# A change to a kernel

A Trainium2 kernel in raw Bass. Each change is traced through the code before it is run; then its result is given, and at the end why.

## The inputs

From the reference program:

~~~python
kernel_name = 'mk_adaln_d1_jaxref_r8_c0910b'
_drawn_inputs = setup_inputs
def setup_inputs(seed: int=0):
    np.random.seed(seed)
    _w = jnp.asarray
    def _L0_attn_setup():
        import jax, jax.numpy as jnp
        import numpy as np
        NUM_HEADS = 16
        BASE = 10000.0
        def _rope(t, cos_t, sin_t):
            k_max = t.shape[-1] // 2
            tr = t.reshape(*t.shape[:-1], k_max, 2)
            x0, x1 = (tr[..., 0], tr[..., 1])
            out = jnp.stack([cos_t * x0 - sin_t * x1, sin_t * x0 + cos_t * x1], axis=-1)
            return out.reshape(t.shape)
        key = jax.random.key(seed)
        ks = jax.random.split(key, 5)
        b, n, c = (4, 512, 128)
        return {'x': jax.random.normal(ks[0], (b, n, c), jnp.float32), 'W_qk': jax.random.normal(ks[1], (2 * c, c), jnp.float32) * 0.02, 'b_qk': jax.random.normal(ks[2], (2 * c,), jnp.float32) * 0.02, 'lepe_w': jax.random.normal(ks[3], (c, 1, 3), jnp.float32) * 0.1, 'lepe_b': jax.random.normal(ks[4], (c,), jnp.float32) * 0.02}
    _L0_attn_in = _L0_attn_setup()
    def _L0_ffn_setup():
        import jax, jax.numpy as jnp
        import numpy as np
        B, N, DIM = (2, 256, 128)
        HEADS, DIM_HEAD, EXPERTS = (8, 64, 8)
        SCALE = DIM_HEAD ** (-0.5)
        key = jax.random.key(seed)
        ks = jax.random.split(key, 6)
        dim_inner = HEADS * DIM_HEAD
        return {'x': jax.random.normal(ks[0], (B, N, DIM), jnp.float32), 'w_q': jax.random.normal(ks[1], (DIM, dim_inner), jnp.float32) * 0.02, 'w_k': jax.random.normal(ks[2], (DIM, dim_inner), jnp.float32) * 0.02, 'w_gate': jax.random.normal(ks[3], (DIM, HEADS * EXPERTS), jnp.float32) * 0.02, 'value_experts': jax.random.normal(ks[4], (EXPERTS, HEADS, DIM, DIM_HEAD), jnp.float32) * 0.02, 'output_experts': jax.random.normal(ks[5], (EXPERTS, HEADS, DIM_HEAD, DIM), jnp.float32) * 0.02}
    _L0_ffn_in = _L0_ffn_setup()
    _L0_c = _w((lambda *s: np.random.randn(*s).astype(np.float32) * 0.05)(4, 128))
    _L0_wmod = _w((lambda *s: np.random.randn(*s).astype(np.float32) * 0.05)(128, 6 * 128) * 128 ** (-0.5))
    _d = {'L0_attn_x': _L0_attn_in['x'], 'L0_attn_W_qk': _L0_attn_in['W_qk'], 'L0_attn_b_qk': _L0_attn_in['b_qk'], 'L0_attn_lepe_w': _L0_attn_in['lepe_w'], 'L0_attn_lepe_b': _L0_attn_in['lepe_b'], 'L0_ffn_w_q': _L0_ffn_in['w_q'], 'L0_ffn_w_k': _L0_ffn_in['w_k'], 'L0_ffn_w_gate': _L0_ffn_in['w_gate'], 'L0_ffn_value_experts': _L0_ffn_in['value_experts'], 'L0_ffn_output_experts': _L0_ffn_in['output_experts'], 'L0_c': _L0_c, 'L0_wmod': _L0_wmod}
    _x0 = _d['L0_attn_x']
    _d['L0_attn_x'] = jax.random.normal(jax.random.fold_in(jax.random.key(seed), 1), (4, 1024, 128), dtype=_x0.dtype)
    del _x0
    return _d
def setup_inputs(seed=0):
    import zlib
    import numpy as np
    out = dict(_drawn_inputs(seed))
    spreads = {}
    factors = {'L0_attn_W_qk': 8.0,
     'L0_attn_b_qk': 24.395,
     'L0_attn_lepe_b': 8.0,
     'L0_ffn_w_q': 8.0,
     'L0_ffn_w_k': 8.0,
     'L0_ffn_w_gate': 8.0,
     'L0_ffn_value_experts': 8.0,
     'L0_ffn_output_experts': 8.0}
    for name, (base, spread) in spreads.items():
        noise = np.random.default_rng([zlib.crc32(name.encode()), seed]).standard_normal(out[name].shape)
        drawn = base * np.exp(spread * noise) if base else spread * noise
        out[name] = jnp.asarray(drawn.astype(out[name].dtype))
    for name, factor in factors.items():
        out[name] = (out[name] * factor).astype(out[name].dtype)
    return out
~~~

## The kernel

This version passes the check below. Parts that the changes do not touch are left out, as marked.

~~~python
from contextlib import ExitStack
import numpy as np
import concourse.bass as bass
from concourse import mybir
B, N, C = 4, 1024, 128
T = N // 128
LH = 16
LD = C // LH
H, K, E = 8, 64, 8
HP = H // 2
EC = E * K // 128
SCALE = float(K) ** -0.5
EPS = 1e-5
MASKED = -1e30
SATURATED = 17.0
MOD_SA, MOD_CA, MOD_GA, MOD_SB, MOD_CB, MOD_GB = range(6)
CONSTS = {"ident": C, "rot": C, "rot_t": C, "same_head": C, "head_of": LH, "rank": E, "expert_of": EC,
          "causal": 128, "causal_t": 128, "row_of": H * 128}
KEPT = 7
CONST_AT = {n: sum(list(CONSTS.values())[:i]) for i, n in enumerate(CONSTS)}
MAX_ORDER = [4, 0, 5, 1, 6, 2, 7, 3]
KEY_ORDER = [0, 4, 1, 5, 2, 6, 3, 7]
HEAD_ORDER = [(what, n) for what, ns in (
    ("max", (0, 1)), ("values", (0, 1)), ("score", (0,)), ("values", (2,)), ("score", (1,)),
    ("max", (2, 3)), ("score", (2,)), ("values", (3,)), ("score", (3,)),
    ("max", (4, 5)), ("values", (4,)), ("score", (4, 5)),
    ("max", (6, 7)), ("values", (5,)), ("score", (6, 7)), ("row", (0,)), ("values", (6, 7)),
) for n in ns]
PROJECTED = [2, 3, 5, 7, 8, 8, 8, 8, 8]
VALUES_MAX = [(t, e) for t in (5, 6) for e in (1, 3, 5, 7)]
P_AT = [128 * (T * j - j * (j - 1) // 2) for j in range(T + 1)]
SMALL_LOADS = 10
DVE_STEPS = 48
def adaln_block(nc, x, w_qk_t, b_q, b_k, lepe_w, lepe_b, w_q, w_k, w_gate, v_exp, o_exp, c_t, w_mod, consts, out):
    f32, bf16, u32, f32r = mybir.dt.float32, mybir.dt.bfloat16, mybir.dt.uint32, mybir.dt.float32r
    ALU, ACT, AX = mybir.AluOpType, mybir.ActivationFunctionType, mybir.AxisListType
    ctx = ExitStack()
    with ctx:
        def sb(name, shape, dt=f32):
            return ctx.enter_context(nc.sbuf_tensor(name, shape, dt))
        per_batch = {}
        def sem(name, per=0):
            made = ctx.enter_context(nc.semaphore(name))
            per_batch[id(made)] = per
            return made
        def own(h):
            return slice(K * (h % 2), K * (h % 2) + K)
        def other(h):
            return own(h + 1)
        def tiles(ap, w=C):
            return ap.rearrange("p (t c) -> p t c", c=w)
        small_loaded = sem("small_loaded")
        proj_loaded = sem("proj_loaded")
        silu_exp_ready = sem("silu_exp_ready")
        silu_ready = sem("silu_ready")
        mod_ps_ready = sem("mod_ps_ready")
        setup_ready = sem("setup_ready")
        wait_carried = sem("wait_carried")
        x_loaded = sem("x_loaded", 16)
        mod_picked = sem("mod_picked", 1)
        var_ready = sem("var_ready", 2)
        rstd_ready = sem("rstd_ready", 2)
        xn_ready = sem("xn_ready", 2 * T)
        xnT_ps = sem("xnT_ps", 2)
        hT_ready = sem("hT_ready", 1)
        h2T_ready = sem("h2T_ready", 1)
        hn_ps = sem("hn_ps", 1)
        hn_ready = sem("hn_ready", 1)
        q_ps = sem("q_ps", 1)
        k_ps = sem("k_ps", 1)
        qmin_ready = sem("qmin_ready", 1)
        kmin_ready = sem("kmin_ready", 1)
        qexp_ready = sem("qexp_ready", 1)
        kexp_ready = sem("kexp_ready", 1)
        qT_ready = sem("qT_ready", 1)
        k_ready = sem("k_ready", 1)
        conv_mid = sem("conv_mid", 1)
        conv_ready = sem("conv_ready", 1)
        kv_ps = sem("kv_ps", 1)
# ... lines 80 to 103 left out
        max_ps = sem("max_ps", T * H)
        max_ready = sem("max_ready", T * H)
        maxrow_ps = sem("maxrow_ps", H)
        maxrow_ready = sem("maxrow_ready", H)
        maxrow_in = sem("maxrow_in", 16 * H)
        q_hi_ready = sem("q_hi_ready", H)
        k_hi_ready = sem("k_hi_ready", H)
# ... lines 111 to 134 left out
        def const(name, rows=128):
            at, tensor = CONST_AT[name], cst
            if at >= kept:
                at, tensor = at - kept, cst_once
            return tensor[0:rows, at:at + CONSTS[name]]
        ident = const("ident")
        wqk_sb = sb("wqk_sb", [C, 2 * C])
# ... lines 142 to 146 left out
        v_w = sb("v_w", [C, E, H * K])
        o_w = sb("o_w", [128, H * EC, C])
        cT_sb, sig_sb, silu_sb = sb("cT_sb", [C, B]), sb("sig_sb", [C, B]), sb("silu_sb", [C, B])
        mod_sb = sb("mod_sb", [C, 6, B])
        ga_row = sb("ga_row", [128, B, C])
        ident_b = sb("ident_b", [128, 128], bf16)
        causal_b, causal_tb = sb("causal_b", [128, 128], bf16), sb("causal_tb", [128, 128], bf16)
        row_of_b = sb("row_of_b", [H, H * 128], bf16)
        ones_sb = sb("ones_sb", [1, 128])
        half_sb = sb("half_sb", [128, T])
        x_sb, x1_sb = sb("x_sb", [128, T, C]), sb("x1_sb", [128, T, C])
        modb, gb_sb = sb("modb", [C, 6]), sb("gb_sb", [C, 1])
        stats, mv, ve = sb("stats", [128, T, 6]), sb("mv", [128, T, 2]), sb("ve", [128, T])
        rstd = sb("rstd", [128, T])
        p_sb = sb("p_sb", [128, 2, P_AT[T]])
        spare = p_sb[:, :, :].rearrange("p a n -> p (a n)")
        xn, att, x1_next = (tiles(spare[:, i * N:(i + 1) * N]) for i in range(3))
        conv, ke, qe, qT, kn = (spare[:, i * N:(i + 1) * N] for i in range(3, 8))
        lg, eq, mask = (spare[:, 4 * N + i * N // 2:4 * N + (i + 1) * N // 2].rearrange("p (t e) -> p t e", e=E)
                        for i in range(3))
        hT = sb("hT", [C, N + 2])
        h2T = sb("h2T", [C, N])
        selT = h2T[0:H, 0:N // 2].bitcast(bf16)
        v_sb = sb("v_sb", [128, T, H, K + 1])
        v_flat = v_sb[:, :, :, :].rearrange("p t h k -> p (t h k)")
        hn = v_flat[:, 0:T * (C + 1)].rearrange("p (t c) -> p t c", c=C + 1)
        yT, out_sb = v_flat[:, 2 * N:3 * N], tiles(v_flat[:, 3 * N:4 * N])
        o_sb = sb("o_sb", [128, T, H, K])
        qk = sb("qk", [128, 2, HP, N])
        q_hl, k_hh = sb("q_hl", [128, 3, N], f32r), sb("k_hh", [128, 3, N], f32r)
        q_hm, k_l1 = sb("q_hm", [128, 2, N], f32r), sb("k_l1", [128, 2, N], f32r)
        spread_all = qk[:, :, :, :].rearrange("p a h n -> p (a h) n")
        z, oT = spread_all[:, 0:4], spread_all[:, 4:8]
        wmod_sb, sign_sb = spread_all[:, 7, 0:6 * C], spread_all[:, 6, 0:B * C]
        cst_once = spread_all[:, 0:2, :].rearrange("p h n -> p (h n)")[:, 0:sum(CONSTS.values()) - kept]
        def wmod_view(m):
            return wmod_sb[:, m * C:(m + 1) * C]
        kv_sb, rkv_sb = sb("kv_sb", [C, C]), sb("rkv_sb", [C, C])
        kvz = sb("kvz", [C, C + LH])
        ksum = sb("ksum", [C, 1])
        den = sb("den", [128, T * LH])
        top, best, sel = sb("top", [128, T * H]), sb("best", [128, T * H]), sb("sel", [128, T * H])
        gate = sb("gate", [128, T * H])
        m8, mrow = sb("m8", [128, 2, T]), sb("mrow", [T, 2, 128], f32r)
        rden = sb("rden", [128, 2, 4])
        PS = ctx.enter_context(nc.psum_tensor("PS", [128, 8 * 512], f32))
        def bank(i, n=1):
            return PS[:, i * 512:(i + n) * 512]
        def max_slot(h, t):
            return bank(4 if h == 0 else 1, 2) if t >= 4 else bank(6 if h == 0 else 0)
        block = ctx.enter_context(nc.Block())
        class Counts:
            def __init__(self, eng, first=0):
                self.eng, self.held, self.start = eng, None, {}
                self.ahead = 0
                self.target = eng.alloc_register(f"{eng.engine.name}_target")
                for per in sorted({p for p in per_batch.values() if p}):
                    self.start[per] = eng.alloc_register(f"{eng.engine.name}_start_{per}")
                    eng.reg_mov(self.start[per], first * per)
            def __call__(self, sem, count):
                per = per_batch[id(sem)]
                count += any(sem is s for s in one_ahead.values()) + self.ahead * per
                assert count > 0
                if self.held != (per, count):
                    self.eng.reg_add(self.target, self.start[per], count)
                    self.held = (per, count)
                return self.target
            def next_batch(self):
                self.held = None
                for per, register in self.start.items():
                    self.eng.reg_add(register, register, per)
        @block.sync
        def _(sp):
            x_v = x.rearrange("b (t p) c -> b p t c", p=128)
            out_v = out.rearrange("b (t p) c -> b p t c", p=128)
            sp.dma_start(x_sb[:], x_v[0, :, :, :]).then_inc(x_loaded, 16)
            small = ((cT_sb[:], c_t), (wmod_sb, w_mod), (cst[:], consts[:, 0:kept]), (cst_once, consts[:, kept:]),
                     (wqk_sb[:], w_qk_t), (bq_sb[:], b_q), (bk_sb[:], b_k), (lw_sb[:], lepe_w), (lb_sb[:], lepe_b),
                     (wg_sb[:], w_gate))
            assert len(small) == SMALL_LOADS
            for dst, src in small:
                sp.dma_start(dst, src).then_inc(small_loaded, 16)
            for dst, src in ((wq_sb[:], w_q), (wk_sb[:], w_k), (v_w[:], v_exp), (o_w[:], o_exp)):
                sp.dma_start(dst, src).then_inc(proj_loaded, 16)
            upto = Counts(sp)
            sp.wait_ge(x1_ready, upto(x1_ready, 1))
            sp.dma_start(x_sb[:], x_v[1, :, :, :]).then_inc(x_loaded, 16)
            def batch(b, load_next):
                for h in range(H):
                    sp.wait_ge(maxrow_ready, upto(maxrow_ready, h + 1))
                    sp.dma_start(q_hm[other(h).start:other(h).start + 1, h % 2, :].bitcast(f32),
                                 mrow[:, h % 2, :].bitcast(f32)).then_inc(maxrow_in, 16)
                if load_next:
                    sp.wait_ge(x1_ready, upto(x1_ready, 2))
                    sp.dma_start(x_sb[:], x_v[b + 2, :, :, :]).then_inc(x_loaded, 16)
                sp.wait_ge(out_ready, upto(out_ready, 1))
                sp.dma_start(out_v[b, :, :, :], out_sb[:]).then_inc(out_stored, 16)
                upto.next_batch()
            with sp.Fori(0, B - 2) as b:
# ... lines 246 to 250 left out
        def _(pool):
            upto = Counts(pool)
            def deviations():
                for k in range(2):
                    pool.wait_ge(var_ready, upto(var_ready, k + 1))
                    nc.gpsimd.tensor_tensor(rstd[:], ve[:], half_sb[:], ALU.pow).then_inc(rstd_ready, 1)
            def lower_keys(h):
                if h >= 2:
                    pool.wait_ge(k_lo_ready, upto(k_lo_ready, h))
                    pool.wait_ge(score_ps, upto(score_ps, T * (h - 1)))
                else:
                    pool.wait_ge(val_ready, upto(val_ready, T if h else 6))
                pool.wait_ge(k_hi_ready, upto(k_hi_ready, h + 1))
                nc.gpsimd.tensor_tensor(k_l1[own(h), h % 2, :], qk[own(h), 1, h // 2, :],
                                        k_hh[own(h), h % 3, :].bitcast(f32), ALU.subtract).then_inc(k_lo_ready, 1)
            def keep_x1():
                pool.wait_ge(x1_ready, upto(x1_ready, 1))
                pool.sem_inc(wait_carried, 1)
                nc.gpsimd.tensor_copy(x1_sb[:], x1_next).then_inc(x1_kept, 1)
# ... lines 270 to 297 left out
        def _(act):
# ... lines 299 to 302 left out
            def modulated():
                act.wait_ge(xnT_ps, upto(xnT_ps, 1))
                act.wait_ge(mod_picked, upto(mod_picked, 1))
                nc.scalar.activation(hT[:, 1:N + 1], bank(0, 2), ACT.Identity,
                                                      scale=modb[:, MOD_CA:MOD_CA + 1],
                                                      bias=modb[:, MOD_SA:MOD_SA + 1]).then_inc(hT_ready, 1)
                act.wait_ge(hT_ready, upto(hT_ready, 1))
                nc.scalar.activation(conv[:], hT[:, 1:N + 1], ACT.Identity,
                                                      scale=lw_sb[:, 1:2], bias=lb_sb[:]).then_inc(conv_mid, 1)
            def exp_keys():
                act.wait_ge(kmin_ready, upto(kmin_ready, 1))
                nc.scalar.activation(ke, ke, ACT.Exp).then_inc(kexp_ready, 1)
            def exp_queries():
                act.wait_ge(qmin_ready, upto(qmin_ready, 1))
                nc.scalar.activation(qe, qe, ACT.Exp).then_inc(qexp_ready, 1)
            def modulated_2():
                act.wait_ge(xnT_ps, upto(xnT_ps, 2))
                nc.scalar.activation(h2T[:], bank(6, 2), ACT.Identity,
                                                       scale=modb[:, MOD_CB:MOD_CB + 1],
                                                       bias=modb[:, MOD_SB:MOD_SB + 1]).then_inc(h2T_ready, 1)
            def double(h):
                act.wait_ge(oT_ps, upto(oT_ps, h // 2 + 1))
                if h >= 4:
                    act.wait_ge(z_ready, upto(z_ready, EC * (h - 3)))
                src = bank(2, 2)[K * (h % 2):K * (h % 2 + 1)]
                nc.scalar.activation(oT[0:K, h % 4, :], src, ACT.Copy)
                nc.scalar.activation(oT[K:2 * K, h % 4, :], src, ACT.Copy).then_inc(oT_ready, 1)
            def batch(last):
                def upper_parts(h, step):
                    q, k = qk[own(h), 0, h // 2, :], qk[own(h), 1, h // 2, :]
                    if step == 0:
                        if h >= 3:
                            act.wait_ge(score_ps, upto(score_ps, T * (h - 2)))
                        nc.scalar.activation(q_hl[own(h), h % 3, :], q, ACT.Copy).then_inc(q_hi_ready, 1)
                    elif step == 1:
                        nc.scalar.activation(k_hh[own(h), h % 3, :], k, ACT.Copy).then_inc(k_hi_ready, 1)
                    else:
                        nc.scalar.activation(k_hh[other(h), h % 3, :], k, ACT.Copy).then_inc(k_hh_ready, 1)
                def projected(t):
                    act.wait_ge(proj_ps, upto(proj_ps, t + 1))
                    nc.scalar.activation(qk[:, t % 2, t // 2, :], bank(4 + 2 * (t % 2), 2),
                                         ACT.Copy).then_inc(proj_ready, 1)
# ... lines 345 to 361 left out
                for h in range(H):
                    if h >= 2:
                        act.wait_ge(av_ps, upto(av_ps, 2 * (h - 1)))
                    for n, j in enumerate(KEY_ORDER):
                        act.wait_ge(score_ps, upto(score_ps, T * h + n + 1))
                        src = bank(3, 2)[:, 128 * j:N] if j < 4 else bank(5)[:, 128 * (j - 4):512]
                        nc.scalar.activation(p_sb[:, h % 2, P_AT[j]:P_AT[j + 1]], src, ACT.Exp,
                                             scale=SCALE).then_inc(prob_ready, 1)
                        if n in (1, 3, 5) and h + 2 < H:
                            upper_parts(h + 2, n // 2)
                        if h == H - 1 and n == 1:
                            act.wait_ge(selT_ps, upto(selT_ps, 1))
                            nc.scalar.activation(selT[:], bank(0, 2)[0:H], ACT.Copy).then_inc(selT_ready, 1)
                for what in (double, 0), (double, 1), modulated, (double, 2), (double, 3), exp_keys, exp_queries, \
                        (double, 4), (double, 5), (double, 6), (double, 7), modulated_2:
                    if isinstance(what, tuple):
                        what[0](what[1])
                    elif not last:
                        upto.ahead = 1
                        what()
                        upto.ahead = 0
                act.wait_ge(z_used, upto(z_used, H * EC))
# ... lines 384 to 394 left out
        def _(dve):
# ... lines 396 to 399 left out
            def link0(ins):
                steps[0] += 1
                ins.then_inc(dve_step, 1)
                dve.wait_ge(dve_step, steps[0])
# ... lines 404 to 428 left out
            def clamp(ap, sign):
                link0(v.tensor_scalar(sign, ap, 0.0, 2.0, ALU.is_ge, ALU.mult))
                link0(v.tensor_scalar(sign, sign, -1.0, None, ALU.add))
                link0(v.tensor_tensor(ap, ap, sign, ALU.mult))
                link0(v.tensor_scalar(ap, ap, 0.25, None, ALU.max))
                link0(v.tensor_tensor(ap, ap, sign, ALU.mult))
            clamp(mod_sb[:, MOD_GB, :], sign_sb[:, 0:B])
# ... lines 436 to 441 left out
            def link(ins):
                links[0] += 1
                ins.then_inc(dve_step, 1)
                dve.wait_ge(dve_step, upto(dve_step, base + links[0] - upto.ahead * DVE_STEPS))
            def variances(src):
                for t in range(T):
                    last = v.bn_stats(stats[:, t, :], src[:, t, :])
                link(last)
                dve.sem_inc(wait_carried, 1)
                for t in range(T):
                    last = v.bn_aggr(mv[:, t, :], stats[:, t, :])
                link(last)
                v.tensor_scalar(ve[:], mv[:, :, 1], EPS, None, ALU.add).then_inc(var_ready, 1)
            def normalised(src, k):
                dve.wait_ge(rstd_ready, upto(rstd_ready, k + 1))
                for t in range(T):
                    v.tensor_scalar(xn[:, t, :], src[:, t, :], mv[:, t, 0:1], rstd[:, t:t + 1],
                                                     ALU.subtract, ALU.mult).then_inc(xn_ready, 1)
            def first_norm(nb):
                link(v.tensor_copy(modb[:], mod_sb[:, :, bass.ds(nb, 1)].rearrange("p m b -> p (m b)")))
                dve.sem_inc(mod_picked, 1)
                dve.wait_ge(x_loaded, upto(x_loaded, 16))
                variances(x_sb)
            def first_norm_2():
                normalised(x_sb, 0)
            def h_natural():
                dve.wait_ge(hn_ps, upto(hn_ps, 1))
                v.tensor_copy(hn[:, :, 0:C], tiles(bank(6, 2)))
                v.memset(hn[:, :, C:C + 1], 1.0).then_inc(hn_ready, 1)
            def keys_min():
                dve.wait_ge(k_ps, upto(k_ps, 1))
                v.tensor_scalar(ke, bank(6, 2), 0.0, None, ALU.min).then_inc(kmin_ready, 1)
            def queries_min():
                dve.wait_ge(q_ps, upto(q_ps, 1))
                v.tensor_scalar(qe, bank(6, 2), bq_sb[:], 0.0, ALU.add, ALU.min).then_inc(qmin_ready, 1)
            def keys():
                dve.wait_ge(kexp_ready, upto(kexp_ready, 1))
                v.scalar_tensor_tensor(kn, bank(6, 2), 1.0, ke, ALU.add, ALU.max).then_inc(k_ready, 1)
            def queries():
                dve.wait_ge(qexp_ready, upto(qexp_ready, 1))
                v.scalar_tensor_tensor(qT, bank(6, 2), bq1_sb[:], qe, ALU.add, ALU.max).then_inc(qT_ready, 1)
            def keys_values():
                dve.wait_ge(kv_ps, upto(kv_ps, 1))
                v.tensor_tensor(kv_sb[:], bank(6)[:, 0:C], const("same_head"), ALU.mult).then_inc(kv_ready, 1)
                link(v.tensor_copy(ksum[:], bank(6)[:, C:C + 1]))
                v.tensor_scalar(kvz[:, C:C + LH], const("head_of"), ksum[:], None, ALU.mult).then_inc(kmean_ready, 1)
            def rotated():
                dve.wait_ge(rkv_ps, upto(rkv_ps, 1))
                v.tensor_copy(rkv_sb[:], bank(7)[:, 0:C]).then_inc(rkv_ready, 1)
            def rotated_back():
                dve.wait_ge(rrkv_ps, upto(rrkv_ps, 1))
                v.tensor_copy(kvz[:, 0:C], bank(6)[:, 0:C]).then_inc(rrkv_ready, 1)
                dve.wait_ge(den_ps, upto(den_ps, 1))
                v.tensor_scalar(den[:], bank(7)[:, 0:T * LH], 1e-6, None, ALU.add).then_inc(den_ready, 1)
                dve.wait_ge(den_ready, upto(den_ready, 1))
                link(v.reciprocal(den[:], den[:]))
            def convolved():
                dve.wait_ge(conv_mid, upto(conv_mid, 1))
                link(v.scalar_tensor_tensor(conv[:], hT[:, 0:N], lw_sb[:, 0:1], conv[:], ALU.mult, ALU.add))
                v.scalar_tensor_tensor(conv[:], hT[:, 2:N + 2], lw_sb[:, 2:3], conv[:],
                                                          ALU.mult, ALU.add).then_inc(conv_ready, 1)
            def attended():
                dve.wait_ge(att_ps, upto(att_ps, 1))
                att_h = att[:].rearrange("p t (h d) -> p (t h) d", d=LD)
                v.tensor_tensor(att_h, tiles(bank(6, 2), LD), den[:].unsqueeze(2).broadcast_to([128, T * LH, LD]),
                                ALU.mult).then_inc(att_ready, 1)
            def residual():
                dve.wait_ge(conv_ps, upto(conv_ps, 1))
                link(v.tensor_tensor(att[:], att[:], tiles(bank(6, 2)), ALU.add))
            def residual_2(nb):
                link(v.tensor_tensor(att[:], att[:], ga_row[:, bass.ds(nb, 1), :].broadcast_to([128, T, C]), ALU.mult))
            def residual_3():
                v.tensor_tensor(x1_next[:], att[:], x_sb[:], ALU.add).then_inc(x1_ready, 1)
            def residual_stats():
                dve.wait_ge(x1_ready, upto(x1_ready, 1))
                variances(x1_next)
            def second_norm():
                normalised(x1_next, 1)
            def batch(b, last):
                dve.wait_ge(logit_ps, upto(logit_ps, 1))
                link(v.tensor_scalar(lg[:], tiles(bank(2), E), SATURATED, None, ALU.min))
                v.tensor_reduce(top[:], lg[:], AX.X, ALU.max).then_inc(top_ready, 1)
                dve.wait_ge(top_ready, upto(top_ready, 1))
                link(v.tensor_tensor(eq[:], lg[:], top[:].unsqueeze(2).broadcast_to([128, T * H, E]), ALU.is_equal))
                link(v.tensor_tensor(eq[:], eq[:], const("rank").unsqueeze(1).broadcast_to([128, T * H, E]), ALU.mult))
                link(v.tensor_reduce(best[:], eq[:], AX.X, ALU.max))
                v.tensor_scalar(sel[:], best[:], -1.0, float(E), ALU.mult, ALU.add)
                link(v.tensor_tensor(mask[:], eq[:], best[:].unsqueeze(2).broadcast_to([128, T * H, E]), ALU.is_equal))
                dve.wait_ge(topexp_ready, upto(topexp_ready, 1))
                link(v.tensor_scalar(gate[:], gate[:], 1.0, None, ALU.add))
                v.reciprocal(gate[:], gate[:]).then_inc(gate_ready, 1)
                def maxima(h, ns):
                    for n in ns:
                        t = MAX_ORDER[n]
                        dve.wait_ge(max_ps, upto(max_ps, T * h + n + 1))
                        v.tensor_reduce(m8[:, h % 2, t:t + 1], max_slot(h, t)[:, 0:128 * (t + 1)], AX.X, ALU.max).then_inc(max_ready, 1)
                def max_row(h):
                    dve.wait_ge(maxrow_ps, upto(maxrow_ps, h + 1))
                    if h >= 2:
                        dve.wait_ge(maxrow_in, upto(maxrow_in, 16 * (h - 1)))
                    v.tensor_scalar(mrow[:, h % 2, :], max_slot(h, 0)[0:T, 0:128], -1.0, None,
                                                         ALU.mult).then_inc(maxrow_ready, 1)
                def lower_queries(h):
                    dve.wait_ge(q_hi_ready, upto(q_hi_ready, h + 1))
                    v.tensor_tensor(q_hl[other(h), h % 3, :], qk[own(h), 0, h // 2, :],
                                    q_hl[own(h), h % 3, :].bitcast(f32), ALU.subtract).then_inc(q_lo_ready, 1)
                def upper_queries(h):
                    if h >= 2:
                        dve.wait_ge(score_ps, upto(score_ps, T * (h - 1)))
                    v.tensor_copy(q_hm[own(h), h % 2, :], q_hl[own(h), h % 3, :].bitcast(f32)).then_inc(q_hm_ready, 1)
                for t in range(T):
                    dve.wait_ge(val_first, upto(val_first, t + 1))
                    for e in range(1, E):
                        dve.wait_ge(val_ps, upto(val_ps, E * t + e + 1))
                        dve.sem_inc(wait_carried, 1)
                        pick = mask[:, t * H:(t + 1) * H, e:e + 1].bitcast(u32).broadcast_to([128, H, K])
                        v.copy_predicated(v_sb[:, t, :, 0:K], pick, tiles(bank((E * t + e) % 4), K)).then_inc(val_picked, 1)
                        if (t, e) in VALUES_MAX:
                            maxima(0, (VALUES_MAX.index((t, e)),))
                        if (t, e) == (T - 1, 4):
                            max_row(0)
                        dve.wait_ge(val_picked, upto(val_picked, (E - 1) * t + e))
                    if t == 3:
                        lower_queries(0)
                        upper_queries(0)
                    if t == 4:
                        lower_queries(1)
                v.memset(v_sb[:, :, :, K:K + 1], 1.0).then_inc(mask_ready, 1)
                def heads_out(h, half):
                    dve.wait_ge(av_ps, upto(av_ps, 2 * h + half + 1))
                    src = bank(6 + half)[:, 0:4 * (K + 1)].rearrange("p (t k) -> p t k", k=K + 1)
                    link(v.reciprocal(rden[:, half, :], src[:, :, K]))
                    g = gate[:].rearrange("p (t h) -> p t h", h=H)[:, 4 * half:4 * half + 4, h]
                    link(v.tensor_tensor(rden[:, half, :], rden[:, half, :], g, ALU.mult))
                    v.tensor_tensor(o_sb[:, 4 * half:4 * half + 4, h, :], src[:, :, 0:K],
                                                    rden[:, half, :].unsqueeze(2).broadcast_to([128, 4, K]), ALU.mult).then_inc(o_ready, 1)
                for h in range(H):
                    if h + 1 < H:
                        maxima(h + 1, range(4))
                        upper_queries(h + 1)
                        maxima(h + 1, (4, 5))
                    if h == H - 1:
                        v.tensor_copy(gb_sb[:], modb[:, MOD_GB:MOD_GB + 1]).then_inc(gb_ready, 1)
                        dve.wait_ge(gb_ready, upto(gb_ready, 1))
                        if not last:
                            upto.ahead = 1
                            first_norm(b + 1)
                            upto.ahead = 0
                    if h >= 1:
                        heads_out(h - 1, 0)
                    if h + 1 < H:
                        maxima(h + 1, (6, 7))
                        max_row(h + 1)
                    if h + 2 < H:
                        lower_queries(h + 2)
                    if h >= 1:
                        heads_out(h - 1, 1)
                if not last:
                    upto.ahead = 1
                    first_norm_2()
                    upto.ahead = 0
                heads_out(H - 1, 0)
                between = {5: [h_natural], 8: [keys_min], 10: [keys], 11: [queries_min], 13: [queries],
                           14: [convolved], 16: [keys_values], 18: [rotated], 20: [rotated_back], 22: [attended],
                           23: [residual], 24: [lambda: residual_2(b + 1)], 25: [residual_3], 26: [residual_stats],
                           27: [second_norm]}
                for n in range(H * EC):
                    h, c = divmod(n, EC)
                    if c == 0:
                        dve.wait_ge(oT_ready, upto(oT_ready, h + 1))
                        dve.wait_ge(selB_ps, upto(selB_ps, h + 1))
                    if n >= 4:
                        dve.wait_ge(z_used, upto(z_used, n - 3))
                    v.scalar_tensor_tensor(z[:, n % 4, :], bank(4, 2), const("expert_of")[:, c:c + 1], oT[:, h % 4, :],
                                           ALU.is_equal, ALU.mult).then_inc(z_ready, 1)
                    if n == 2:
                        heads_out(H - 1, 1)
                    if not last:
                        upto.ahead = 1
                        for step in between.get(n, ()):
                            step()
                        upto.ahead = 0
                dve.wait_ge(y_ps, upto(y_ps, 1))
                dve.wait_ge(x1_kept, upto(x1_kept, 1))
                v.tensor_tensor(out_sb, x1_sb[:], tiles(bank(2, 2)), ALU.add).then_inc(out_ready, 1)
                if not last:
                    assert links[0] == DVE_STEPS, links[0]
                upto.next_batch()
            first_norm(0)
            first_norm_2()
            h_natural()
            keys_min()
            keys()
            queries_min()
            queries()
            keys_values()
            rotated()
            convolved()
            rotated_back()
            attended()
# ... lines 642 to 652 left out
        def _(pe):
# ... lines 654 to 663 left out
            def transpose_tiles(first, src, signal, width=128, waits=None):
                for t in range(T):
                    if waits:
                        waits(t)
                    last = nc.tensor.transpose(bank(first, 2)[0:width, t * 128:(t + 1) * 128], src(t), ident)
                last.then_inc(signal, 1)
            def x_turned():
                transpose_tiles(0, lambda t: xn[:, t, :], xnT_ps,
                                waits=lambda t: pe.wait_ge(xn_ready, upto(xn_ready, t + 1)))
            def h_turned():
                pe.wait_ge(hT_ready, upto(hT_ready, 1))
                transpose_tiles(6, lambda t: hT[:, 1 + t * 128:1 + (t + 1) * 128], hn_ps)
            def keys():
                pe.wait_ge(hn_ready, upto(hn_ready, 1))
                for i in range(2):
                    mm(bank(6 + i), ones_sb[:], bk_sb[:].unsqueeze(1).broadcast_to([1, 4, C]), start=True, stop=True)
                    for t in range(4):
                        n = 4 * i + t
                        last = mm(bank(6 + i)[:, t * C:(t + 1) * C], hT[:, 1 + n * 128:1 + (n + 1) * 128],
                                  wqk_sb[:, C:2 * C], start=False, stop=True, skip_group_check=True)
                last.then_inc(k_ps, 1)
            def queries():
                pe.wait_ge(k_ready, upto(k_ready, 1))
                for i in range(2):
                    last = mm(bank(6 + i), wqk_sb[:, 0:C], hT[:, 1 + i * 512:1 + (i + 1) * 512], start=True, stop=True)
                last.then_inc(q_ps, 1)
            def keys_values():
                pe.wait_ge(qT_ready, upto(qT_ready, 1))
                for t in range(T):
                    last = mm(bank(6)[:, 0:C + 1], kn[:, t * C:(t + 1) * C], hn[:, t, :], start=t == 0, stop=t == T - 1)
                last.then_inc(kv_ps, 1)
            def rotated():
                pe.wait_ge(kv_ready, upto(kv_ready, 1))
                mm(bank(7)[:, 0:C], const("rot_t"), kv_sb[:], start=True, stop=True).then_inc(rkv_ps, 1)
            def rotated_back():
                pe.wait_ge(rkv_ready, upto(rkv_ready, 1))
                pe.wait_ge(kmean_ready, upto(kmean_ready, 1))
                mm(bank(6)[:, 0:C], const("rot"), rkv_sb[:], start=True, stop=True).then_inc(rrkv_ps, 1)
                for t in range(T):
                    last = mm(bank(7)[:, t * LH:(t + 1) * LH], qT[:, t * 128:(t + 1) * 128], kvz[:, C:C + LH],
                              start=True, stop=True)
                last.then_inc(den_ps, 1)
            def attended():
                pe.wait_ge(rrkv_ready, upto(rrkv_ready, 1))
                pe.wait_ge(den_ready, upto(den_ready, 1))
                for t in range(T):
                    last = mm(bank(6, 2)[:, t * C:(t + 1) * C], qT[:, t * 128:(t + 1) * 128], kvz[:, 0:C],
                              start=True, stop=True)
                last.then_inc(att_ps, 1)
            def conv_turned():
                pe.wait_ge(conv_ready, upto(conv_ready, 1))
                pe.wait_ge(att_ready, upto(att_ready, 1))
                transpose_tiles(6, lambda t: conv[:, t * 128:(t + 1) * 128], conv_ps)
            def x1_turned():
                transpose_tiles(6, lambda t: xn[:, t, :], xnT_ps,
                                waits=lambda t: pe.wait_ge(xn_ready, upto(xn_ready, T + t + 1)))
            def projection(t):
                if t >= 2:
                    pe.wait_ge(proj_ready, upto(proj_ready, t - 1))
                w = (wq_sb, wk_sb)[t % 2][:, t // 2 * 128:(t // 2 + 1) * 128]
                for i in range(2):
                    last = mm(bank(4 + 2 * (t % 2) + i), w, h2T[:, i * 512:(i + 1) * 512], start=True, stop=True)
                last.then_inc(proj_ps, 1)
            def batch(last_batch):
                def max_tile(h, n):
                    t = MAX_ORDER[n]
                    if n >= 2:
                        pe.wait_ge(max_ready, upto(max_ready, T * h + n - 1))
                    elif h:
                        pe.wait_ge(max_ready, upto(max_ready, T * h))
                        pe.wait_ge(maxrow_ready, upto(maxrow_ready, h))
                    dst = max_slot(h, t)
                    if n == 0:
                        pe.wait_ge(q_lo_ready, upto(q_lo_ready, h + 1))
                        pe.wait_ge(k_hh_ready, upto(k_hh_ready, h + 1))
                    q = q_hl[:, h % 3, t * 128:(t + 1) * 128]
                    w = 128 * (t + 1)
                    for at in range(0, w, 512):
                        to = min(at + 512, w)
                        mm(dst[:, at:to], q, k_hh[:, h % 3, at:to], start=True, stop=True)
                    mm(dst[:, w - 128:w], ident_b[:], causal_b[:], start=False, stop=True,
                                       skip_group_check=True).then_inc(max_ps, 1)
                def max_row(h):
                    pe.wait_ge(max_ready, upto(max_ready, T * (h + 1)))
                    nc.tensor.transpose(max_slot(h, 0)[0:T, 0:128], m8[:, h % 2, :], ident).then_inc(maxrow_ps, 1)
                def score_tile(h, n):
                    j = KEY_ORDER[n]
                    if n >= 2:
                        pe.wait_ge(prob_ready, upto(prob_ready, T * h + n - 1))
                    else:
                        if h:
                            pe.wait_ge(prob_ready, upto(prob_ready, T * h))
                        pe.wait_ge(maxrow_in, upto(maxrow_in, 16 * (h + 1)))
                    dst, off = (bank(3, 2), 0) if j < 4 else (bank(5), 512)
                    if n == 0:
                        pe.wait_ge(q_hm_ready, upto(q_hm_ready, h + 1))
                        pe.wait_ge(k_lo_ready, upto(k_lo_ready, h + 1))
                    edge = max(512, 128 * (j + 1)) if j < 4 else N
                    spans = [(at, to) for at, to in ((128 * j, edge), (edge, N)) if at < to]
                    for k, q, start in ((k_hh[:, h % 3], q_hl[:, h % 3], True), (k_l1[:, h % 2], q_hm[:, h % 2], False)):
                        for at, to in spans:
                            last = mm(dst[:, at - off:to - off], k[:, j * 128:(j + 1) * 128], q[:, at:to], start=start,
                                      stop=True, skip_group_check=not start)
                    at = 128 * j
                    return mm(dst[:, at - off:at - off + 128], ident_b[:], causal_tb[:], start=False, stop=True,
                              skip_group_check=True)
                def av_tile(h, i):
                    need = 1 + max(KEY_ORDER.index(j) for j in range(i + 1))
                    pe.wait_ge(prob_ready, upto(prob_ready, T * h + need))
                    half = i // 4
                    if i % 4 == 0 and h:
                        pe.wait_ge(o_ready, upto(o_ready, 2 * (h - 1) + half + 1))
                    for j in range(i + 1):
                        at = P_AT[j] + 128 * (i - j)
                        last = mm(bank(6 + half)[:, (i % 4) * (K + 1):(i % 4 + 1) * (K + 1)],
                                  p_sb[:, h % 2, at:at + 128], v_sb[:, j, h, :], start=j == 0, stop=j == i)
                    if i % 4 == 3:
                        last.then_inc(av_ps, 1)
                pe.wait_ge(out_ready, upto(out_ready, 0))
                for t in range(T):
                    last = mm(bank(2)[:, t * H * E:(t + 1) * H * E], h2T[:, t * 128:(t + 1) * 128], wg_sb[:],
                              start=True, stop=True)
                last.then_inc(logit_ps, 1)
                for t in range(T):
                    for e in range(E):
                        n = E * t + e
                        if n == 2:
                            pe.wait_ge(top_ready, upto(top_ready, 1))
                        if n >= 4:
                            t4, e4 = divmod(n - 4, E)
                            if e4:
                                pe.wait_ge(val_picked, upto(val_picked, (E - 1) * t4 + e4))
                            else:
                                pe.wait_ge(val_first, upto(val_first, t4 + 1))
                        mm(bank(n % 4), h2T[:, t * 128:(t + 1) * 128], v_w[:, e, :],
                                          start=True, stop=True).then_inc(val_ps, 1)
                        if e == 1:
                            for n in range(*PROJECTED[t:t + 2]):
                                projection(n)
                        if (t, e) == VALUES_MAX[0]:
                            pe.wait_ge(proj_ready, upto(proj_ready, 2 * HP))
                        if (t, e) in VALUES_MAX:
                            max_tile(0, VALUES_MAX.index((t, e)))
                        if (t, e) == (T - 1, 3):
                            max_row(0)
                pe.wait_ge(val_picked, upto(val_picked, T * (E - 1)))
                pe.wait_ge(val_first, upto(val_first, T))
                pe.wait_ge(maxrow_ready, upto(maxrow_ready, 1))
                for h in range(H):
                    if h == 1:
                        pe.wait_ge(val_ready, upto(val_ready, T))
                        pe.wait_ge(mask_ready, upto(mask_ready, 1))
                    if h == H - 1:
                        pe.wait_ge(max_ready, upto(max_ready, T * H))
                        pe.wait_ge(maxrow_ready, upto(maxrow_ready, H))
                        transpose_tiles(0, lambda t: sel[:, t * H:(t + 1) * H], selT_ps, width=H)
                    for what, n in HEAD_ORDER:
                        if what == "max" and h + 1 < H:
                            max_tile(h + 1, n)
                        if what == "row" and h + 1 < H:
                            max_row(h + 1)
                        if what == "score" and h < H:
                            score_tile(h, n).then_inc(score_ps, 1)
                        if what == "values" and h >= 1:
                            av_tile(h - 1, n)
                def turn_pair(h):
                    if h:
                        pe.wait_ge(oT_ready, upto(oT_ready, h))
                    pe.wait_ge(o_ready, upto(o_ready, 2 * (h + 2)))
                    transpose_tiles(2, lambda t: o_sb[:, t, h:h + 2, :].rearrange("p h k -> p (h k)"), oT_ps)
                def spread_experts(h):
                    if h:
                        pe.wait_ge(z_ready, upto(z_ready, EC * h))
                    for i in range(2):
                        last = mm(bank(4 + i), row_of_b[:, h * 128:(h + 1) * 128], selT[:, i * 512:(i + 1) * 512],
                                  start=True, stop=True)
                    last.then_inc(selB_ps, 1)
                pe.wait_ge(prob_ready, upto(prob_ready, T * H))
                turn_pair(0)
                pe.wait_ge(selT_ready, upto(selT_ready, 1))
                spread_experts(0)
                for n in range(4):
                    av_tile(H - 1, n)
                if not last_batch:
                    upto.ahead = 1
                    x_turned()
                    upto.ahead = 0
                for n in range(4, T):
                    av_tile(H - 1, n)
                between = {1: h_turned, 4: keys, 7: queries, 11: keys_values, 13: rotated,
                           15: rotated_back, 18: attended, 20: conv_turned, 27: x1_turned}
                for n in range(H * EC):
                    h, c = divmod(n, EC)
                    pe.wait_ge(z_ready, upto(z_ready, n + 1))
                    if not last_batch and n == 0:
                        upto.ahead = 1
                        pe.wait_ge(hT_ready, upto(hT_ready, 1))
                        upto.ahead = 0
                    for i in range(2):
                        last = mm(bank(i), o_w[:, n, :], z[:, n % 4, i * 512:(i + 1) * 512],
                                  start=n == 0, stop=n == H * EC - 1)
                    last.then_inc(z_used, 1)
                    if c == 2 and h % 2 == 0 and h + 2 < H:
                        turn_pair(h + 2)
                    if c == 0 and h + 1 < H:
                        spread_experts(h + 1)
                    if n == 1:
                        pe.wait_ge(o_ready, upto(o_ready, 2 * H))
                    if not last_batch and n in between:
                        upto.ahead = 1
                        between[n]()
# ... lines 875 to 897 left out
def constants():
# ... lines 899 to 914 left out
    }
    return np.concatenate([np.asarray(parts[n], np.float32) for n in CONSTS], axis=1)
def kernel(L0_attn_x, L0_attn_W_qk, L0_attn_b_qk, L0_attn_lepe_w, L0_attn_lepe_b, L0_ffn_w_q, L0_ffn_w_k,
           L0_ffn_w_gate, L0_ffn_value_experts, L0_ffn_output_experts, L0_c, L0_wmod):
# ... lines 919 to 934 left out
    aps = {n: nc.dram_tensor(n, a.shape, mybir.dt.from_np(a.dtype), kind="ExternalInput").ap()
           for n, a in arrays.items()}
    out = nc.dram_tensor("out", (B, N, C), mybir.dt.float32, kind="ExternalOutput").ap()
    adaln_block(nc, out=out, **aps)
    return run_bass_kernel_spmd(nc, [arrays], core_ids=[0]).results[0]["out"]
~~~

## The check

Each version is built for the chip and then run in the instruction-level simulator with its race detector on. The run must end, and the outputs must be finite and agree with the reference within bounds. A version can fail by a data race, a semaphore race, a deadlock, NaN or inf, wrong values, a read of memory that it has not written, or a refusal by the build. The simulator fills memory that was never written with NaN and refuses most reads of bytes that still belong to an earlier tile.

## Change 1, to the kernel above

~~~diff
--- before.py
+++ after.py
@@ -27,7 +27,10 @@
     ("max", (6, 7)), ("values", (5,)), ("score", (6, 7)), ("row", (0,)), ("values", (6, 7)),
 ) for n in ns]
 PROJECTED = [2, 3, 5, 7, 8, 8, 8, 8, 8]
-VALUES_MAX = [(t, e) for t in (5, 6) for e in (1, 3, 5, 7)]
+VALUES_MAX = {(t, e): (h, n) for h, at in enumerate(
+    (((4, 0), (4, 2), (4, 4), (4, 6), (5, 0), (5, 2), (5, 4), (5, 6)),
+     ((6, 1), (6, 3), (6, 5), (6, 7), (7, 1), (7, 2), (7, 4), (7, 5)))) for n, (t, e) in enumerate(at)}
+VALUES_ROW = {(6, 0): 0, (7, 7): 1}
 P_AT = [128 * (T * j - j * (j - 1) // 2) for j in range(T + 1)]
 SMALL_LOADS = 10
 DVE_STEPS = 48
@@ -193,7 +196,7 @@
         def bank(i, n=1):
             return PS[:, i * 512:(i + n) * 512]
         def max_slot(h, t):
-            return bank(4 if h == 0 else 1, 2) if t >= 4 else bank(6 if h == 0 else 0)
+            return bank(4 if h < 2 else 1, 2) if t >= 4 else bank(6 if h < 2 else 0)
         block = ctx.enter_context(nc.Block())
         class Counts:
             def __init__(self, eng, first=0):
@@ -551,20 +554,24 @@
                     v.tensor_copy(q_hm[own(h), h % 2, :], q_hl[own(h), h % 3, :].bitcast(f32)).then_inc(q_hm_ready, 1)
                 for t in range(T):
                     dve.wait_ge(val_first, upto(val_first, t + 1))
+                    if (t, 0) in VALUES_MAX:
+                        maxima(VALUES_MAX[t, 0][0], (VALUES_MAX[t, 0][1],))
+                    if (t, 0) in VALUES_ROW:
+                        max_row(VALUES_ROW[t, 0])
                     for e in range(1, E):
                         dve.wait_ge(val_ps, upto(val_ps, E * t + e + 1))
                         dve.sem_inc(wait_carried, 1)
                         pick = mask[:, t * H:(t + 1) * H, e:e + 1].bitcast(u32).broadcast_to([128, H, K])
                         v.copy_predicated(v_sb[:, t, :, 0:K], pick, tiles(bank((E * t + e) % 4), K)).then_inc(val_picked, 1)
                         if (t, e) in VALUES_MAX:
-                            maxima(0, (VALUES_MAX.index((t, e)),))
-                        if (t, e) == (T - 1, 4):
-                            max_row(0)
+                            maxima(VALUES_MAX[t, e][0], (VALUES_MAX[t, e][1],))
                         dve.wait_ge(val_picked, upto(val_picked, (E - 1) * t + e))
-                    if t == 3:
+                        if (t, e) in VALUES_ROW:
+                            max_row(VALUES_ROW[t, e])
+                    if t == 2:
                         lower_queries(0)
                         upper_queries(0)
-                    if t == 4:
+                    if t == 3:
                         lower_queries(1)
                 v.memset(v_sb[:, :, :, K:K + 1], 1.0).then_inc(mask_ready, 1)
                 def heads_out(h, half):
@@ -576,9 +583,11 @@
                     v.tensor_tensor(o_sb[:, 4 * half:4 * half + 4, h, :], src[:, :, 0:K],
                                                     rden[:, half, :].unsqueeze(2).broadcast_to([128, 4, K]), ALU.mult).then_inc(o_ready, 1)
                 for h in range(H):
+                    if 2 <= h + 1 < H:
+                        maxima(h + 1, range(4))
                     if h + 1 < H:
-                        maxima(h + 1, range(4))
                         upper_queries(h + 1)
+                    if 2 <= h + 1 < H:
                         maxima(h + 1, (4, 5))
                     if h == H - 1:
                         v.tensor_copy(gb_sb[:], modb[:, MOD_GB:MOD_GB + 1]).then_inc(gb_ready, 1)
@@ -589,7 +598,7 @@
                             upto.ahead = 0
                     if h >= 1:
                         heads_out(h - 1, 0)
-                    if h + 1 < H:
+                    if 2 <= h + 1 < H:
                         maxima(h + 1, (6, 7))
                         max_row(h + 1)
                     if h + 2 < H:
@@ -745,6 +754,8 @@
                                        skip_group_check=True).then_inc(max_ps, 1)
                 def max_row(h):
                     pe.wait_ge(max_ready, upto(max_ready, T * (h + 1)))
+                    if h == 1:
+                        pe.wait_ge(maxrow_in, upto(maxrow_in, 16))
                     nc.tensor.transpose(max_slot(h, 0)[0:T, 0:128], m8[:, h % 2, :], ident).then_inc(maxrow_ps, 1)
                 def score_tile(h, n):
                     j = KEY_ORDER[n]
@@ -800,27 +811,28 @@
                         if e == 1:
                             for n in range(*PROJECTED[t:t + 2]):
                                 projection(n)
-                        if (t, e) == VALUES_MAX[0]:
+                        if VALUES_MAX.get((t, e)) == (0, 0):
                             pe.wait_ge(proj_ready, upto(proj_ready, 2 * HP))
                         if (t, e) in VALUES_MAX:
-                            max_tile(0, VALUES_MAX.index((t, e)))
-                        if (t, e) == (T - 1, 3):
-                            max_row(0)
+                            max_tile(*VALUES_MAX[t, e])
+                        if (t, e) in VALUES_ROW:
+                            max_row(VALUES_ROW[t, e])
                 pe.wait_ge(val_picked, upto(val_picked, T * (E - 1)))
                 pe.wait_ge(val_first, upto(val_first, T))
-                pe.wait_ge(maxrow_ready, upto(maxrow_ready, 1))
+                pe.wait_ge(max_ready, upto(max_ready, 2 * T))
                 for h in range(H):
                     if h == 1:
                         pe.wait_ge(val_ready, upto(val_ready, T))
                         pe.wait_ge(mask_ready, upto(mask_ready, 1))
+                        pe.wait_ge(maxrow_ready, upto(maxrow_ready, 2))
                     if h == H - 1:
                         pe.wait_ge(max_ready, upto(max_ready, T * H))
                         pe.wait_ge(maxrow_ready, upto(maxrow_ready, H))
                         transpose_tiles(0, lambda t: sel[:, t * H:(t + 1) * H], selT_ps, width=H)
                     for what, n in HEAD_ORDER:
-                        if what == "max" and h + 1 < H:
+                        if what == "max" and 2 <= h + 1 < H:
                             max_tile(h + 1, n)
-                        if what == "row" and h + 1 < H:
+                        if what == "row" and 2 <= h + 1 < H:
                             max_row(h + 1)
                         if what == "score" and h < H:
                             score_tile(h, n).then_inc(score_ps, 1)
~~~

### Trace

1. Hunks in order.
 - `VALUES_MAX` becomes a dict: head 0 tiles at (4,0),(4,2),(4,4),(4,6),(5,0),(5,2),(5,4),(5,6), and head 1 tiles at (6,1),(6,3),(6,5),(6,7),(7,1),(7,2),(7,4),(7,5). `VALUES_ROW` puts row 0 at (6,0) and row 1 at (7,7).
 - `max_slot`: head 1 moves from banks 1-2 and 0 to banks 4-5 and 6.
 - DVE value loop: maxima and row also at e = 0, row after the `val_picked` wait, `lower_queries(0)`/`upper_queries(0)` moved from t=3 to t=2, `lower_queries(1)` from t=4 to t=3.
 - DVE head loop: maxima and row only for heads 2 to 7.
 - PE `max_row(1)`: extra wait on `maxrow_in` 16.
 - PE value loop: tiles and rows by dict.
 - After it: `maxrow_ready` 1 is replaced by `max_ready` 16, and `maxrow_ready` 2 is awaited at h == 1. PE head loop skips head 1.

2. Counts of `max_ps` and `max_ready`. PE and DVE walk (t,e) in the same order, so tiles run (0,0)..(0,7),(1,0)..(1,7). DVE handles e = 0 before its `for e in range(1, E)`, which keeps that order. The head loop adds heads 2 to 7. Total is 64 for each, matching `T * H`. Rows: 2 + 6 = 8, matching `H`.

3. Are banks 4 to 6 free at (4,0)? `PROJECTED` issues projections 2 at t=0; 3,4 at t=1; 5,6 at t=2; 7 at t=3. Tile (0,0) waits `proj_ready` 8 first, through `VALUES_MAX.get((t, e)) == (0, 0)`, so ACT has read banks 4 to 7. Closed.

4. Does the first head stall? PE at (4,0): value n=32 needs n-4=28, which is (3,4), `val_picked` 25. Then `max_tile(0,0)` needs `q_lo_ready` 1, which DVE gives at the end of t=2. DVE at t=4 waits `val_first` 5 and `max_ps` 1; neither needs a later DVE step. Tile n=2 at (4,4) waits `max_ready` 1, given at DVE (4,0). Value n=36 waits `val_first` 5, from value (4,0), already issued. Tile n=7 at (5,6) waits `max_ready` 6, given at DVE (5,2). No cycle here between PE and DVE.

5. Row 0. PE at (6,0): value n=48 waits `val_picked` 39 (5,4), then `max_row(0)` waits `max_ready` 8, given at DVE (5,6), whose value n=46 is issued. The transpose overwrites bank 6 after the eighth reduction. DVE at t=6 waits `val_first` 7, then `maxrow_ps` 1, then writes `mrow[:, 0]`. The key (6,0) is never met inside the e loop, so the row is not done twice.

6. Head 1 in the value loop. (6,1): tile n=0 (t=4, banks 4-5) waits `max_ready` 8, `maxrow_ready` 1, `q_lo_ready` 2, `k_hh_ready` 2. Tile n=1 (t=0) overwrites bank 6 only after `maxrow_ready` 1, so the row 0 read is finished. (7,1) n=4 waits `max_ready` 11, tile 2 at DVE (6,5). (7,2) n=5 waits 12, tile 3 at DVE (6,7). (7,4) n=6 waits 13, given at DVE (7,1); (7,5) n=7 waits 14, at DVE (7,2). Each giver's value and tile are issued beforehand.

7. Row 1. PE at (7,7) has issued value n=63, then waits `max_ready` 16 (DVE (7,5)) and `maxrow_in` 16. The latter needs SP: `maxrow_ready` 1 is given at DVE t=6, and the DMA is SP's first item of the batch. DVE completes (7,6),(7,7), then waits `maxrow_ps` 2. Ends.

8. Can two row DMAs on `maxrow_in` mix? SP does not wait between them. DMA 1 needs `maxrow_ready` 2, after `maxrow_ps` 2, after PE saw `maxrow_in` at 16. The Trainium skill's DMA page warns that two DMAs in flight on one semaphore can meet a count early; here DMA 0 is complete before DMA 1 is issued. `score_tile(0,0)` and `(0,1)` wait 16 again while DMA 1 may be counting 17 to 32, but PE has already passed 16. DVE `max_row(2)` waits 16 after a `maxrow_ps` that follows PE's wait for 32. The added line closes this.

9. Does the earlier DMA 1 hurt `q_hm`? It writes partition 0, slot 1. DVE `upper_queries(1)` writes partitions 64-127 of slot 1, so they are disjoint. The previous reader of that slot is head 7 of the previous batch, behind which PE's later work follows. `mrow[:, 1]` and `m8[:, 1]` likewise had their previous consumer before head 7's scores finished. `m8[:, 0]` for head 2 is rewritten after DVE saw `maxrow_ps` 1.

10. Scores over head 1's banks. `score_tile(0,0)` writes banks 3-4, later 5. `pe.wait_ge(max_ready, ... 2 * T)` covers DVE reads of 4-5; `val_picked` 56 covers bank 3. DVE's row read of bank 6 can run at that time, but scores touch only 3 to 5. The first writer of bank 6 is `av_tile(0,0)` at h == 1, behind `maxrow_ready` 2. Head 2 tiles in banks 0 to 2 start at h == 1 too, with the values picked. The removed wait for `maxrow_ready` 1 is covered by head 1's first tile.

11. DVE head loop, h=0: `upper_queries(1)`, then `lower_queries(2)` waiting `q_hi_ready` 3, which ACT gives in head 0 at n=1. That needs scores (0,0),(0,1), requiring `maxrow_in` 16, `q_hm_ready` 1 and `k_lo_ready` 1, none later in DVE. `q_hl` slot 2 is not read by heads 0 or 1. At h=1, `maxima(2)` meets PE's first "max" entries, whose `q_lo_ready` 3 was already given.

12. ACT's order in its value loop is left out. DVE now wants `q_hi_ready` 1 at the end of t=2 and 2 at the end of t=3; PE wants `k_hh_ready` 1 at (4,0) and 2 at (6,1). While DVE waits after t=2, PE can still issue values up to (3,3) and projection 7, so ACT may work through its t=3 share. After t=3 it may similarly reach t=4. PE at (4,0) allows ACT's t=4 share, and at (6,1) its t=6 share. Splitting after those points would stall; the printed lines do not show such a placement. Queries of heads 0 and 1 need only projection 0, and keys projection 1, both early.

13. Values: reductions, masks and transposes are the same arithmetic in other banks. Tile t=7 spans 1024 columns over banks 4-5, two 512-column matmuls; tiles t<4 fit bank 6. No new shape or operand arises.

14. The riskiest new access is row 1's DMA beside row 0's on `maxrow_in`, closed by `pe.wait_ge(maxrow_in, upto(maxrow_in, 16))`; next is bank 6 before `av_tile(0,0)`, closed by `maxrow_ready` 2. The remaining doubt is a stall on ACT's unseen order. The forecast is a pass.

Verdict before the run: it passes the check (chance of passing: 77 in 100).

### Result

The version passed the check.

## Why change 1 passed

A near version failed with a semaphore race:

~~~text
SemaphoreRace: SP (I-90) increments semaphore 156:maxrow_in from 16 to 32 and is not ordered after PE (I-3816)'s wait for it >= 16, which can be met by SP (I-87) (incremented it to 16) and also by this update: on hardware the wait may pass after either.
~~~

From that version to this one:

~~~diff
--- before.py
+++ after.py
@@ -755,4 +755,6 @@
                 def max_row(h):
                     pe.wait_ge(max_ready, upto(max_ready, T * (h + 1)))
+                    if h == 1:
+                        pe.wait_ge(maxrow_in, upto(maxrow_in, 16))
                     nc.tensor.transpose(max_slot(h, 0)[0:T, 0:128], m8[:, h % 2, :], ident).then_inc(maxrow_ps, 1)
                 def score_tile(h, n):
~~~

The weakest place is `maxrow_in`. SP issues one row DMA per head, gated only by `maxrow_ready` at h + 1. Both rows are now produced in the value loop, so `max_row(1)` at (7, 7) precedes every `score_tile` wait. Before the change, head 1's row came after all the score entries of `HEAD_ORDER`, so `score_tile(0, 0)` and `score_tile(0, 1)` had already waited for 16, and that order protected the semaphore.

In the near version the PE transpose for row 1 could lead through `maxrow_ps` 2 and `maxrow_ready` 2 to the second DMA, while the first was unfinished and PE's wait for 16 was still ahead. The message says exactly this: SP (I-90) raises the count from 16 to 32 without order after PE (I-3816)'s wait for >= 16. That wait is likely the one in `score_tile(0, 0)`.

The added `pe.wait_ge(maxrow_in, upto(maxrow_in, 16))` stands before the transpose, so DMA 0 has fully landed and been observed before DMA 1 can be issued. The rule comes from the message; the Trainium skill's DMA page gives its hardware side, since engine completions of two DMAs in flight can jointly fill one count.

Bank 6 is kept by `maxrow_ready` 1 before head 1's first tiles and `maxrow_ready` 2 before `av_tile(0, 0)`.

The trace in hindsight. The forecast was right. Step 8 decided it: it named the two row DMAs on one semaphore and the added PE wait that separates them.

Step 12 is false in "PE can still issue values up to (3,3)". Value n = 28 is (3, 4); it looks back to n = 24, which is (3, 0), so it waits only for `val_first` 4. The block is at n = 29, (3, 5), which needs `val_picked` 22. The stall conclusion does not suffer.

Step 12 also rested on ACT's left-out value loop. The pass settles that doubt: ACT's real order gives `q_hi_ready` and `k_hh_ready` in time for the earlier uses.

To carry over. When a change moves a row's production ahead of the consumer's first wait, check that each DMA increment on a shared counting semaphore is still ordered after each wait for the previous count, or after the increments that the wait counted, by following the chain that releases the next DMA.
